# A change to a kernel

A Trainium2 kernel in raw Bass. Each change is traced through the code before it is run; then its result is given, and at the end why.

## The inputs

From the reference program:

~~~python
kernel_name = 'mk_gnn_resnorm_d1_gnn_r8_42d599'
_drawn_inputs = setup_inputs
def setup_inputs(seed: int=0):
    np.random.seed(seed)
    _w = jnp.asarray
    def _rec_inputs():
        import jax
        import jax.numpy as jnp
        _gk = jax.random.key(seed)
        x = -0.000202 + 1 * jax.random.normal(jax.random.fold_in(_gk, 1), (6250, 128), jnp.float32)
        src = jax.random.randint(jax.random.fold_in(_gk, 2), (100000,), 0, 6250, jnp.int32)
        dst = jnp.minimum((6250 * jax.random.uniform(jax.random.fold_in(_gk, 3), (100000,)) ** 2.0).astype(jnp.int32), 49999)
        _o = jnp.argsort(dst, stable=True)
        src = src[_o]
        dst = dst[_o]
        return (x, src, dst)
    x, src, dst = _rec_inputs()
    def _L0_gnn_setup():
        import jax, jax.numpy as jnp
        import numpy as np
        N_NODES = 6250
        N_EDGES = 100000
        NODE_DIM = 128
        HIDDEN = 256
        def _glorot(key, shape):
            fan_in, fan_out = (shape[0], shape[1])
            lim = np.sqrt(6.0 / (fan_in + fan_out)).astype(np.float32)
            return jax.random.uniform(key, shape, jnp.float32, -lim, lim)
        key = jax.random.key(seed)
        ks = jax.random.split(key, 12)
        node_features = jax.random.normal(ks[0], (N_NODES, NODE_DIM), jnp.float32)
        edge_index = jax.random.randint(ks[1], (2, N_EDGES), 0, N_NODES, jnp.int64)
        return {'node_features': node_features, 'edge_index': edge_index, 'Wm1': _glorot(ks[2], (2 * NODE_DIM, HIDDEN)), 'bm1': jnp.zeros((HIDDEN,), jnp.float32), 'Wm2': _glorot(ks[3], (HIDDEN, HIDDEN)), 'bm2': jnp.zeros((HIDDEN,), jnp.float32), 'Wm3': _glorot(ks[4], (HIDDEN, NODE_DIM)), 'bm3': jnp.zeros((NODE_DIM,), jnp.float32), 'Wn1': _glorot(ks[5], (2 * NODE_DIM, HIDDEN)), 'bn1': jnp.zeros((HIDDEN,), jnp.float32), 'Wn2': _glorot(ks[6], (HIDDEN, NODE_DIM)), 'bn2': jnp.zeros((NODE_DIM,), jnp.float32)}
    _L0_gnn_all = _L0_gnn_setup()
    _L0_gnn_in = {k: v for k, v in _L0_gnn_all.items() if k in ('Wm1', 'bm1', 'Wm2', 'bm2', 'Wm3', 'bm3', 'Wn1', 'bn1', 'Wn2', 'bn2')}
    del _L0_gnn_all
    return {'x': x, 'src': src, 'dst': dst, 'L0_gnn_Wm1': _L0_gnn_in['Wm1'], 'L0_gnn_bm1': _L0_gnn_in['bm1'], 'L0_gnn_Wm2': _L0_gnn_in['Wm2'], 'L0_gnn_bm2': _L0_gnn_in['bm2'], 'L0_gnn_Wm3': _L0_gnn_in['Wm3'], 'L0_gnn_bm3': _L0_gnn_in['bm3'], 'L0_gnn_Wn1': _L0_gnn_in['Wn1'], 'L0_gnn_bn1': _L0_gnn_in['bn1'], 'L0_gnn_Wn2': _L0_gnn_in['Wn2'], 'L0_gnn_bn2': _L0_gnn_in['bn2']}
def setup_inputs(seed=0):
    import zlib
    import numpy as np
    out = dict(_drawn_inputs(seed))
    spreads = {'L0_gnn_bm1': (0.0, 0.79),
     'L0_gnn_bm2': (0.0, 0.382),
     'L0_gnn_bm3': (0.0, 0.382),
     'L0_gnn_bn1': (0.0, 0.1),
     'L0_gnn_bn2': (0.0, 0.1)}
    factors = {}
    for name, (base, spread) in spreads.items():
        noise = np.random.default_rng([zlib.crc32(name.encode()), seed]).standard_normal(out[name].shape)
        drawn = base * np.exp(spread * noise) if base else spread * noise
        out[name] = jnp.asarray(drawn.astype(out[name].dtype))
    for name, factor in factors.items():
        out[name] = (out[name] * factor).astype(out[name].dtype)
    return out
~~~

## The kernel

This version passes the check below. Parts that the changes do not touch are left out, as marked.

~~~python
from contextlib import ExitStack
import numpy as np
import concourse.bass as bass
from concourse import mybir
F32 = mybir.dt.float32
F32R = mybir.dt.float32r
I32 = mybir.dt.int32
I16 = mybir.dt.int16
ALU = mybir.AluOpType
ACT = mybir.ActivationFunctionType
AX = mybir.AxisListType
P = 128
TB = 2
EB = TB * P
U = 4
R = 4
RB = 4
RC = 2
AHEAD = 2
BACK = 5
LAG = AHEAD + 1
XB = 7
XA = 5
SPAN = 64
STRIDE = 96
QUARTER = 32
EPS = 1e-5
WHY = "worked out from nodes' numbers"
def gnn_layer(nc, x, src, dst, Wm1, bm1, Wm2, bm2, Wm3, bm3, Wn1, bn1, Wn2, bn2, out):
    N, D = x.shape
    (E,) = src.shape
    H = Wm1.shape[1]
    KH = H // P
    NW = -(-N // P)
    NLAST = N - (NW - 1) * P
    NBE = -(-E // EB)
    NB = -(-NBE // U) * U
    GR = 4
    BG = NB // GR
    NI = NB // U
    PAD_DST = NW * P - 1
    GW = 4
    NG = -(-NW // GW)
    HC = H + 2
    NFE = (NW * P - 1) // SPAN
    assert D == P and H == 2 * P and BG <= P and NI >= 5 and BACK == U + 1 and NW >= 4 and NW * P > N
    assert NW % GW == 1
    assert NG >= 11 and NW <= 64 and NFE < 128 and U == R and U % RB == 0 and U == 2 * RC
    a_table = nc.dram_tensor("a_table", [NW * P, H], F32, kind="Internal").ap()
    b_table = nc.dram_tensor("b_table", [(NW * P + SPAN) * 2, H], F32, kind="Internal").ap()
    rel_dram = nc.dram_tensor("rel_dram", [NB, EB], I16, kind="Internal").ap()
    mm_dram = nc.dram_tensor("mm_dram", [NB, 2], I32, kind="Internal").ap()
    with ExitStack() as ctx:
        def sb(name, shape, dt):
            return ctx.enter_context(nc.sbuf_tensor(name, shape, dt))
        def sem(name):
            return ctx.enter_context(nc.semaphore(name))
        f_x = sb("f_x", [P, NW, D], F32)
        agg = sb("agg", [P, (NW + 1) * HC], F32)
        iota16 = sb("iota16", [P, TB, P], I16)
        node_half_i = sb("node_half_i", [P, NFE + 1], I32)
        node_half = sb("node_half", [P, NFE + 1], F32)
        first_node = sb("first_node", [P, NW], F32)
        from_quarter = sb("from_quarter", [P, P // QUARTER], F32)
        to_quarter = sb("to_quarter", [P, P // QUARTER], F32)
        src_idx = sb("src_idx", [P, NB * TB], I32)
        dst_col = sb("dst_col", [P, NB * TB], F32)
        words_sp = sb("words_sp", [1, NB], I32)
        words_act = sb("words_act", [1, NB + 2 * U], I32)
        words_pe = sb("words_pe", [1, NB + 2 * U], I32)
        words_dve = sb("words_dve", [1, NB + 2 * U], I32)
        flags_act = sb("flags_act", [1, NI], I32)
        w2 = sb("w2", [P, 2, KH, H], F32R)
        b2_bc = sb("b2_bc", [P, TB, H], F32)
        b3_rows = sb("b3_rows", [P, H], F32R)
        bn2_rows = sb("bn2_rows", [P, D], F32R)
# ... lines 77 to 86 left out
        onehot = sb("onehot", [P, U + 1, TB, P], F32R)
# ... lines 88 to 90 left out
        FAR = 2
        FURTHER = U
        WORK = 11910
        work = sb("work", [P, WORK], F32)
        bank = [ctx.enter_context(nc.psum_tensor(f"bank{i}", [P, 512], F32)) for i in range(4)]
        sums = ctx.enter_context(nc.psum_tensor("sums", [P, 1024], F32))
        bank += [sums[:, 0:512], sums[:, 512:1024]]
        bank += [ctx.enter_context(nc.psum_tensor(f"bank{i}", [P, 512], F32)) for i in range(6, 8)]
        SUM = 4
        H2 = (2, 3, 6, 7)
        wab = h1[:, 0, :, :]
        b1_bc = rel[:, :, :].rearrange("p c e -> p (c e)").bitcast(F32)[:, 0:H]
# ... lines 103 to 106 left out
        x_parts += [[b_win[:, 2 * a:2 * a + 2, :] for a in range(2)]]
        assert XB == len(x_parts)
        wna = onehot_t[:, 0:2, :]
        class Carve:
            def __init__(self, region, limit):
                self.region, self.at, self.limit = region, 0, limit
            def __call__(self, *shape):
                cols = int(np.prod(shape))
                v = self.region[:, self.at:self.at + cols]
                self.at += cols
                assert self.at <= self.limit, self.at
                if len(shape) == 2:
                    return v.rearrange("p (a b) -> p a b", a=shape[0])
                if len(shape) == 3:
                    return v.rearrange("p (a b c) -> p a b c", a=shape[0], b=shape[1])
                if len(shape) == 4:
                    return v.rearrange("p (a b c d) -> p a b c d", a=shape[0], b=shape[1], c=shape[2])
                return v
        carve = Carve(a_edge[:, :, :].rearrange("p a h -> p (a h)"), R * TB * H)
        edges_in = carve(2 * GR * EB).bitcast(I32)
        carve = Carve(work, WORK)
        hx_more = carve(NW * P)
        a_out = carve(2, GW, H)
        b_out = [v.rearrange("p (w a h) -> p w a h", w=GW, a=2) for v in (
# ... lines 131 to 137 left out
        b3_hi, b3_lo = carve(H), carve(H)
        carve = Carve(agg, NW * HC)
        row_quarter = carve(NB).bitcast(I32)
        row_third = carve(NB).bitcast(I32)
# ... lines 142 to 162 left out
        carve = Carve(work, WORK)
        hx = [f_x[:, :, :].rearrange("p w d -> p (w d)"), carve(NW * P)]
        x_res = carve(3, GW, D)
        f_cnt, f_rec = carve(2, GW), carve(2, GW)
# ... lines 167 to 172 left out
        F_ROW, F_UPD = 5, 4
        F_HID = ((2, 3), (6, 7))
# ... lines 175 to 212 left out
        s_xz = sem("s_last_x_zeroed")
        s_xt = sem("s_x_transposed")
        s_xh = sem("s_x_hi")
        s_xl = sem("s_x_lo")
        s_pa = sem("s_a_product")
        s_pb = sem("s_b_product")
        s_ac = sem("s_a_copied")
        s_as = [sem(f"s_a_stored{k}") for k in range(2)]
        s_bh = sem("s_b_hi")
        s_bl = sem("s_b_lo")
        s_bs = [sem(f"s_b_stored{k}") for k in range(3)]
        s_hx = sem("s_hx_product")
        s_hxa = sem("s_hx_copied")
        s_bz = sem("s_b_end_stored")
        s_zero = sem("s_agg_zeroed")
        s_g = [sem(f"s_gathered{k}") for k in range(R)]
        s_rc = [sem(f"s_rel_loaded{c}") for c in range(RC)]
        s_bw = [sem(f"s_b_win_loaded{c}") for c in range(RB)]
        s_bf = sem("s_b_far_loaded")
        s_ot = [sem(f"s_onehot_t_made{k}") for k in range(U)]
        s_otf = sem("s_far_onehot_t_made")
        s_ex = sem("s_expanded")
        s_exf = sem("s_far_expanded")
        s_h1h = sem("s_h1_hi")
        s_h1l = [sem(f"s_h1_lo{k}") for k in range(U)]
        s_w2 = sem("s_last_h2_product")
        s_bits = sem("s_banks_written")
        s_sz = sem("s_sum_bank_zeroed")
        s_h2h = sem("s_h2_hi")
        s_h2l = [sem(f"s_h2_lo{k}") for k in range(U)]
        s_ohm = sem("s_further_onehot_made")
        s_mask = sem("s_quarter_masks")
        s_wrap = sem("s_edges_wrapped")
        s_sg = sem("s_last_segments_summed")
        s_sgm = sem("s_further_segments_summed")
        s_add = sem("s_sums_added")
        s_fw = sem("s_wn2_loaded")
        s_xr = [sem(f"s_x_again_loaded{k}") for k in range(3)]
        s_f1 = sem("s_count_clamped")
        s_f2 = sem("s_count_inverted")
        s_fm = sem("s_mean")
        s_fmt = sem("s_mean_transposed")
        s_fc = sem("s_features_copied")
        s_fse = sem("s_hx_in_bank")
        s_flo = sem("s_features_lo")
        s_fnb = sem("s_shift_made")
        s_frz = sem("s_mask_rows_zeroed")
        s_fr = sem("s_mask_row")
        s_fh = sem("s_hidden_product")
# ... lines 262 to 271 left out
        def size(g):
            return min(GW, NW - g * GW) if 0 <= g < NG else 0
        def node_rows(table, g, each=1):
            n = size(g)
            return table[g * GW * P * each:(g * GW + n) * P * each, :].rearrange("(p n) c -> p (n c)", n=n * each)
        def columns(at, n):
            return at if n == GW else at[:, 0, 0:n * P]
        def in_pairs(at, n):
            return at[:, 0:n * P].rearrange("p (q c) -> p q c", q=2) if n == GW else at[:, 0:n * P]
        def x_part(g, a):
            return columns(x_parts[g % XB][a], size(g))
        def x_part_of(g, a, w):
            return x_parts[g % XB][a][:, w // 2, w % 2 * P:(w % 2 + 1) * P]
        def b_groups(g):
            return [NG - 2, NG - 1] if g == NG else [g - 1] if 1 <= g < NG - 1 else []
        TWICE = (XA, XA + 3)
        def x_groups(g):
            done = max(g - XA, 0) + sum(XA <= t < g for t in TWICE)
            return list(range(done, NG if g == NG else min(done + 1 + (g in TWICE), NG))) if g >= XA else []
        X_LAST = [NG - 1, NG - 2, NG - 3]
        assert x_groups(NG) == sorted(X_LAST) and all(g >= XB + x for x in range(NG - 3) for g in (XB + x,)
                                                      if x not in x_groups(g))
        X_ORDER = [k for k in range(NG - 3)] + X_LAST
        def x_banks(k):
            return (2, 3) if k == NG - 2 else (6, 7)
        def x_nth(k):
            return X_ORDER.index(k) + 1
        BOTH = (NG - 4) // 3 * 3
        def b_at(g):
            return g % 3 if g < BOTH else (g - BOTH) % 2
        def b_uses(k, g):
            return sum(b_at(j) == k for j in range(g))
        def by_nodes(at, g, w):
            n = size(g)
            return at[:, 0:n * P].rearrange("p (w j a) -> p j a w", w=n, j=n)[:, w, :, :] if n == GW \
                else at[:, 0:P]
        def pair(g, q):
            return 2 * g + q + 1
        def f_hid(g, h):
            at = g * GW * HC + h * size(g) * P
            return agg[:, at:at + size(g) * P]
        def by_dve(g):
            return g >= NG - 4
        def f_y(g):
            return hx[0][:, g * GW * P:(g * GW + size(g)) * P]
        def f_out(g):
            return hx[1][:, g * GW * P:(g * GW + size(g)) * P].rearrange("p (w d) -> p w d", d=D)
        def bodies(e, body):
            body(0)
            body(1)
            with nc.Fori(2, NI - 1, engines=bass.OrderedEngineSet([e.engine]), head_slot={e.engine: 0}) as i:
                body(i)
            body(NI - 1)
        def there(i, k):
            return not isinstance(i, int) or 0 <= U * i + k < NBE
        def among_last(i, k, n):
            return isinstance(i, int) and U * i + k >= NBE - n
        def nth_last(i, k, n):
            return U * i + k - (NBE - n) + 1
        def steps(i, back=BACK):
            return range(U + back) if isinstance(i, int) and i == NI - 1 else range(U)
        def words_of(i, back=BACK):
            return -(-len(steps(i, back)) // U) * U
        def nth(i, k, each=1):
            return i * each + k // U * each + each
        def load_words(e, words, first, n, top):
            return nc.values_load_multi_w_load_instructions(
                words[0:1, bass.ds(first, n)], engines=[e.engine], min_val=0, max_val=top,
                skip_runtime_bounds_check_because=WHY)[1]
        def within(v, low, top):
            return nc.s_assert_within(v, low, top, skip_runtime_bounds_check_because=WHY)
        ACT_TOP = PAD_DST + 2**13 * NFE
        PE_TOP = NFE + 128 * (NW - 1) + 2**13
        DVE_TOP = 255 + 256 + 512 * NFE + 2**16 * (NW - 1) + 2**22
        assert NW * P // QUARTER <= 256
        full = E // EB
        assert (GR - 1) * BG <= full
        loads = []
        for n in range(2):
# ... lines 351 to 356 left out
        NPAIR = pair(NG - 1, (size(NG - 1) + 1) // 2 - 1)
        block = ctx.enter_context(nc.Block())
        @block.sync
        def _(sp):
            def load_x(g):
                if g < NG - 1:
                    sp.dma_start(f_x[:, g * GW:(g + 1) * GW, :].rearrange("p n d -> p (n d)"), node_rows(x, g)
                                 ).then_inc(s_x[g], 16)
                else:
                    sp.wait_ge(s_xz, 1)
                    sp.dma_start(f_x[0:NLAST, NW - 1, :], x[N - NLAST:N, :]).then_inc(s_x[g], 16)
            load_x(0)
            sp.dma_start(w_stage[:, 0:2 * H].rearrange("p (k h) -> p k h", k=2),
# ... lines 370 to 390 left out
            for t in range(TB):
                sp.dma_start(b2_bc[:, t, :], bm2.partition_broadcast(P)).then_inc(s_b2, 16)
            sp.dma_start(w3[:, :, :], Wm3.rearrange("(k p) d -> p k d", p=P)).then_inc(s_w3, 16)
            for k in range(2):
# ... lines 395 to 399 left out
            def last_pair(g):
                return pair(g, (size(g) + 1) // 2 - 1)
# ... lines 402 to 431 left out
            def body(i):
                first = load_words(sp, words_sp, i * U, U, PAD_DST)
                for k in range(U):
                    if there(i, k - RB):
                        sp.wait_ge(s_ex, i * U + (k - RB + (2 if k % 2 == 0 else 1)))
                    if k % 2 == 0:
                        sp.dma_start(rel[:, k // 2, :].rearrange("p (b e) -> p b e", b=2),
                                     rel_dram[bass.ds(i * U + k, 2), :].partition_broadcast(P)
                                     ).then_inc(s_rc[k // 2], 16)
                    if there(i, k):
                        sp.dma_start(b_win[:, k % RB, :].bitcast(F32),
                                     b_table[bass.ds(first[k] * 2, P), :]).then_inc(s_bw[k % RB], 16)
            bodies(sp, body)
            def load_x_again(g):
                if g < NG - 1:
                    sp.dma_start(x_res[:, g % 3, :, :].rearrange("p n d -> p (n d)"), node_rows(x, g)
                                 ).then_inc(s_xr[g % 3], 16)
                else:
                    sp.dma_start(x_res[0:NLAST, g % 3, 0, :], x[N - NLAST:N, :]).then_inc(s_xr[g % 3], 16)
# ... lines 451 to 464 left out
        def _(pool):
# ... lines 466 to 470 left out
            pool.memset(edges_in[:, (2 * GR - 1) * EB:2 * GR * EB], 0).then_inc(s_pad, 1)
            pool.memset(f_x[:, NW - 1, :], 0.0).then_inc(s_xz, 1)
            pool.memset(ones2[:, :].bitcast(F32), 0.0).then_inc(s_zeros, 1)
            for rows in (b3_rows, bn2_rows):
# ... lines 475 to 478 left out
            pool.iota(node_half_i[:, :], pattern=[[P, NFE + 1]], base=0, channel_multiplier=1,
                      allow_small_or_imprecise_dtypes=True).then_inc(s_const, 1)
            pool.iota(first_node[:, :], pattern=[[P, NW]], base=0, channel_multiplier=0,
                      allow_small_or_imprecise_dtypes=True).then_inc(s_const, 1)
            pool.iota(iota16[:, :, :], pattern=[[0, TB], [1, P]], base=0, channel_multiplier=0,
# ... lines 484 to 514 left out
            for b in range(NBE):
                if b >= R:
                    pool.wait_ge(s_ex, b - R + 1)
                for t in range(TB):
                    pool.indirect_dma_start(a_edge[:, b % R * TB + t, :], None, a_table,
                                            bass.IndirectOffsetOnAxis(ap=src_idx[:, b * TB + t:b * TB + t + 1],
                                                                      axis=0)
                                            ).then_inc(s_g[b % R], 16)
            pool.wait_ge(s_w2, LAG)
            for k in range(2):
                pool.memset(f_row[k].bitcast(F32), 0.0).then_inc(s_frz, 1)
        @block.scalar
        def _(act):
            act.wait_ge(s_w, 16)
            act.copy(wab[:, 0, :], w_stage[:, 0:2 * H]).then_inc(s_hi, 1)
            def edge_columns(n, col):
                for g in range(GR):
                    act.wait_ge(s_et, n * GR + g // 2 * 2 + 2)
                    act.copy(col[:, g * BG * TB:(g + 1) * BG * TB].rearrange("p (b t) -> p t b", t=TB),
                             bank[6 + g // 2][:, g % 2 * TB * BG:(g % 2 + 1) * TB * BG]
                             .rearrange("p (t b) -> p t b", t=TB)).then_inc(s_ec, 1)
            def b_hi(k):
                n = size(k)
                for q in range((n + 1) // 2):
                    m = min(n - 2 * q, 2)
                    act.wait_ge(s_pb, pair(k, q))
                    if q == 0 and b_uses(b_at(k), k):
                        act.wait_ge(s_bs[b_at(k)], 16 * b_uses(b_at(k), k))
                    if q == 0 and k == 2:
                        act.wait_ge(s_efs, 1)
                        act.wait_ge(s_efd, 1)
                        act.wait_ge(s_wrap, 1)
                    act.copy(b_out[b_at(k)][:, 2 * q:2 * q + m, 0, :],
                             bank[4 + q][:, 0:m * H].rearrange("p (w h) -> p w h", h=H)).then_inc(s_bh, 1)
            def copy_hx(k):
                n = size(k)
                act.wait_ge(s_hx, x_nth(k))
                for h, to in enumerate((hx[0], hx_more)):
                    act.activation(to[:, k * GW * P:(k * GW + n) * P], bank[x_banks(k)[h]][:, 0:n * P],
                                   ACT.Identity, bias=bn1_col[:, h:h + 1]).then_inc(s_hxa, 1)
            for g in range(NG + 1):
                n = size(g)
                if n:
                    act.wait_ge(s_xt, g + 1)
                    if g >= XB:
                        act.wait_ge(s_hx, g - XB + 1)
                    act.copy(x_part(g, 0), in_pairs(bank[g % 2], n)).then_inc(s_xh, 1)
                if g == 3:
                    act.wait_ge(s_wn, 16)
                    act.copy(wna[:, 0, :], wn1[:, 0, :]).then_inc(s_hi, 1)
                if g == 4:
                    edge_columns(0, src_idx)
                if g == 5:
                    act.wait_ge(s_w2in, 16)
                    act.copy(w2[:, 0, :, :].rearrange("p k h -> p (k h)"), w_stage[:, 2 * H:4 * H]
                             ).then_inc(s_hi, 1)
                    act.wait_ge(s_rows, 16)
                    act.copy(rows_hi[0:2, :].bitcast(F32R), rows_in[0:2, :]).then_inc(s_hi, 1)
                    act.wait_ge(s_bn1, 16 * KH)
                if g == 7:
                    edge_columns(1, dst_col)
                if g < NG:
                    for k in x_groups(g)[0:1]:
                        copy_hx(k)
                for k in b_groups(g):
                    b_hi(k)
                if g < NG:
                    for k in x_groups(g)[1:2]:
                        copy_hx(k)
            for k in X_LAST:
                copy_hx(k)
            act.wait_ge(s_b2, 32)
            act.wait_ge(s_hxa, 2 * NG)
            act.wait_ge(s_fl, 1)
            more = act.alloc_register("far_rows_act")
            act.reg_mov(more, 1)
            def load_far(word):
                with act.If(word > 2**13 - 1):
                    with act.Fori(1, within(word >> 13, 1, NFE) + 1) as j:
                        act.wait_ge(s_exf, more)
                        act.reg_add(more, more, 1)
                        node = within((word & (2**13 - 1)) + j * SPAN, 0, NW * P)
                        act.dma_start(b_far[:, :].bitcast(F32), b_table[bass.ds(node * 2, P), :]
                                      ).then_inc(s_bf, 16)
            def put_b2(k):
                act.copy(bank[H2[k % U]][:, :], b2_bc[:, :, :].rearrange("p t h -> p (t h)"))
            def body(i):
                if isinstance(i, int) and i == 0:
                    load_far(load_words(act, words_act, 0, 1, ACT_TOP)[0])
                far = load_words(act, flags_act, i, 1, NFE)[0]
                for k in steps(i):
                    if there(i, k):
                        if isinstance(i, int) and U * i + k < LAG:
                            put_b2(k)
                        act.wait_ge(s_ex, i * U + (k + 1))
                        act.activation(h1[:, k % U, 0, :], bank[k % 2][:, :], ACT.Relu).then_inc(s_h1h, 1)
                        if there(i, k - U):
                            act.wait_ge(s_h2l[k % U], nth(i, k - U))
                        if not isinstance(i, int) or U * i + k >= LAG:
                            put_b2(k)
                    if there(i, k - LAG):
                        if among_last(i, k - LAG, LAG):
                            act.wait_ge(s_w2, nth_last(i, k - LAG, LAG))
                        act.activation(h2_hi[:, (k - LAG) % U, :, 0:H],
                                       bank[H2[(k - LAG) % U]][:, :].rearrange("p (t h) -> p t h", t=TB),
                                       ACT.Relu).then_inc(s_h2h, 1)
                    if there(i, k) and there(i, k + 1):
                        with act.If(far > 0):
                            load_far(load_words(act, words_act, i * U + (k + 1), 1, ACT_TOP)[0])
            bodies(act, body)
            def put_hx(g):
                for h in range(KH):
                    act.copy(bank[F_HID[g % 2][h]][:, 0:size(g) * P],
                             hx[h][:, g * GW * P:(g * GW + size(g)) * P]).then_inc(s_fse, 1)
            act.wait_ge(s_hxa, 2 * NG)
            act.wait_ge(s_fm, 1)
            put_hx(0)
            for g in range(NG + 4):
                n = size(g)
                if n:
# ... lines 635 to 637 left out
                    for h in range(KH):
                        act.copy(f_feat[:, g % 2, h, 0:n * P], bank[h][:, 0:n * P]).then_inc(s_fc, 1)
                    if g == 0:
                        act.wait_ge(s_frz, 2)
                    act.copy(f_row[g % 2][0:2, 0:n * P], bank[F_ROW][0:2, 0:n * P]).then_inc(s_fr, 1)
                n = size(g - 1)
                if n:
# ... lines 645 to 652 left out
                n, k = size(g - 4), (g - 4) % 2
                if n and not by_dve(g - 4):
                    act.wait_ge(s_fnb, g - 3)
                    for w in range(n):
# ... lines 657 to 664 left out
        def _(dve):
# ... lines 666 to 668 left out
            def make_bn2_rows():
                dve.wait_ge(s_const, 8)
                dve.wait_ge(s_hi, 4)
                dve.tensor_tensor(rows_lo[0:2, :], rows_in[0:2, :], rows_hi[0:2, :], ALU.subtract
                                  ).then_inc(s_lo, 1)
                dve.wait_ge(s_lo, 1)
                dve.tensor_scalar(rows_hi[0:2, :], rows_hi[0:2, :], ident[0:2, 0:1], None, ALU.mult
                                  ).then_inc(s_lo, 1)
                dve.wait_ge(s_lo, 2)
                dve.scalar_tensor_tensor(bn2_rows[0:2, :], rows_lo[0:2, :], ident[0:2, 1:2], rows_hi[0:2, :],
                                         ALU.mult, ALU.add).then_inc(s_split, 1)
            def half_nodes():
                dve.tensor_single_scalar(node_half_i[:, :], node_half_i[:, :], 1, ALU.arith_shift_right
                                         ).then_inc(s_half, 1)
                dve.wait_ge(s_half, 1)
                dve.tensor_copy(node_half[:, :], node_half_i[:, :]).then_inc(s_half, 1)
            def split_w2():
                dve.wait_ge(s_hi, 3)
                dve.tensor_tensor(w2[:, 1, :, :].rearrange("p k h -> p (k h)"), w_stage[:, 2 * H:4 * H],
                                  w2[:, 0, :, :].rearrange("p k h -> p (k h)").bitcast(F32), ALU.subtract
                                  ).then_inc(s_w2s, 1)
            dst_f = edges_f[0:BG, 0:GR, :]
            def first_and_last():
                dve.wait_ge(s_efd, 1)
                dve.tensor_single_scalar(dst_place[0:BG, :, :].rearrange("p g e -> p (g e)"),
                                         edges_in[0:BG, 0:GR * EB], P - 1, ALU.bitwise_and).then_inc(s_wrap, 1)
                for n, op in enumerate((ALU.min, ALU.max)):
                    dve.tensor_reduce(minmax[0:BG, n:2 * GR:2], dst_f, AX.X, op).then_inc(s_mm, 1)
# ... lines 697 to 725 left out
            def copy_w3_t():
                dve.wait_ge(s_w3t, 1)
                dve.tensor_copy(w3_t[:, :], bank[0][:, 0:KH * P]).then_inc(s_w3c, 1)
# ... lines 729 to 746 left out
            def ranges_and_spans():
                dve.wait_ge(s_row, 16)
                dve.tensor_single_scalar(row_quarter[0:1, :], lowest, 5, ALU.arith_shift_right).then_inc(s_rw, 1)
                dve.tensor_copy(words_sp[0:1, :], lowest).then_inc(s_rw, 1)
                dve.tensor_tensor(far, highest, lowest, ALU.subtract).then_inc(s_rw, 1)
                dve.wait_ge(s_rw, 3)
                dve.tensor_scalar(row_third[0:1, :], row_quarter[0:1, :], 171.0, None, ALU.mult).then_inc(s_rw, 1)
                dve.tensor_single_scalar(far, far, 6, ALU.arith_shift_right).then_inc(s_rw, 1)
                dve.wait_ge(s_rw, 5)
                dve.tensor_single_scalar(row_third[0:1, :], row_third[0:1, :], 9, ALU.arith_shift_right
                                         ).then_inc(s_rw, 1)
# ... lines 758 to 793 left out
            def flags_of_bodies():
                dve.tensor_reduce(flags_act[0:1, :], row_far[0:1, 1:1 + NB].rearrange("p (b u) -> p b u", u=U), AX.X,
                                  ALU.max).then_inc(s_fl, 1)
            for g in range(NG + 1):
# ... lines 798 to 825 left out
                for q in range((n + 1) // 2):
                    m = min(n - 2 * q, 2)
                    dve.wait_ge(s_pa, pair(k, q))
                    if k == 0 and q == 0:
                        dve.wait_ge(s_b1, 16)
                    if k >= 2 and q == 0:
                        dve.wait_ge(s_as[k % 2], k // 2 * 16)
                    dve.tensor_tensor(a_out[:, k % 2, 2 * q:2 * q + m, :],
# ... lines 834 to 867 left out
            dve.reg_mov(left, 0)
            def make_onehot_t(i, k):
                at = k % 2 * EB
                if k % 2 == 0:
                    dve.wait_ge(s_rc[k // 2 % RC], nth(i, k, 16))
                dve.wait_ge(s_bw[k % RB], nth(i, k, 16))
                dve.wait_ge(s_g[k % R], nth(i, k, 16 * TB))
                dve.tensor_scalar(onehot_t[:, k % 2, :], rel[:, k // 2 % RC, at:at + EB],
                                  node_half[:, 0:1], None, ALU.is_equal).then_inc(s_ot[k % U], 1)
            def make_far_onehot_t(k, j):
                dve.wait_ge(s_exf, far_t)
                dve.reg_add(far_t, far_t, 1)
                at = k % 2 * EB
                dve.tensor_scalar(onehot_t[:, FAR, :], rel[:, k // 2 % RC, at:at + EB],
                                  node_half[:, bass.ds(j, 1)], None, ALU.is_equal).then_inc(s_otf, 1)
            def far_onehots_t(k, word):
                with dve.Fori(1, within((word >> 9) & 127, 1, NFE) + 1) as j:
                    make_far_onehot_t(k, j)
            def make_onehot(slot, i, k, w):
                return dve.scalar_tensor_tensor(
                    onehot[:, slot, :, :], iota16[:, :, :], first_node[:, bass.ds(w, 1)],
                    dst_col[:, bass.ds(i * (U * TB) + k * TB, TB)].unsqueeze(2).to_broadcast([P, TB, P]),
                    ALU.add, ALU.is_equal)
            def make_further_onehot(i, k, j):
                dve.wait_ge(s_sgm, more)
                dve.reg_add(more, more, 1)
                make_onehot(FURTHER, i, k, j).then_inc(s_ohm, 1)
            def bank_at(which):
                return sums[:, bass.ds(within(dve.snap(which), 0, 512), HC)]
            def half_of(which, start, j, half):
                quarter = within(start & 3, 0, 3)
                w = within((start >> 2) + j, 0, NW - 1)
                mask = (from_quarter, to_quarter)[half]
                return agg[:, bass.ds((w + half) * HC, HC)], bank_at(which), mask[:, bass.ds(quarter, 1)]
            def add_half(in_agg, at, mask):
                return dve.scalar_tensor_tensor(in_agg, at, mask, in_agg, ALU.mult, ALU.add)
            def end_range(i, k, word):
                start = word & 255
                dve.reg_mov(left, start)
                first = half_of(own, start, 0, 0)
                if among_last(i, k, BACK + 1):
                    dve.wait_ge(s_sg, nth_last(i, k, BACK + 1))
                dve.wait_ge(s_add, added)
                add_half(*first)
                further = (word >> 16) & 63
                with dve.If(further > 0):
                    add_half(*half_of(own, start, 0, 1)).then_inc(s_add, 1)
                    dve.reg_add(added, added, 1)
                    with dve.Fori(1, within(further, 1, NW - 1) + 1) as j:
                        make_further_onehot(i, k, j)
                        halves = [half_of(other, start, j, half) for half in range(2)]
# ... lines 919 to 922 left out
                        dve.reg_add(added, added, 1)
                dve.reg_mov(swap, own)
                dve.reg_mov(own, other)
                dve.reg_mov(other, swap)
            def end_second_half():
                add_half(*half_of(other, within(dve.snap(left), 0, 255), 0, 1)).then_inc(s_add, 1)
                dve.reg_add(added, added, 1)
            dve.nop().then_inc(s_add, 1)
            def body(i):
                words = load_words(dve, words_dve, i * U, words_of(i, BACK + 2), DVE_TOP)
                if isinstance(i, int) and i == 0:
                    make_onehot_t(0, 0)
                    make_onehot_t(0, 1)
                    word = load_words(dve, words_act, 0, 1, ACT_TOP)[0]
                    with dve.If(word > 2**13 - 1):
                        with dve.Fori(1, within(word >> 13, 1, NFE) + 1) as j:
                            make_far_onehot_t(0, j)
                for k in steps(i, BACK + 2):
                    word = words[k]
                    if there(i, k):
                        dve.wait_ge(s_h1h, i * U + (k + 1))
                        dve.scalar_tensor_tensor(h1[:, k % U, 1, :], bank[k % 2][:, :], 0.0,
                                                 h1[:, k % U, 0, :].bitcast(F32), ALU.max, ALU.subtract
                                                 ).then_inc(s_h1l[k % U], 1)
                    if there(i, k - LAG):
                        j = (k - LAG) % U
                        make_onehot(j, i, k - LAG, 0)
                        dve.wait_ge(s_h2h, i * U + (k - LAG + 1))
                        dve.scalar_tensor_tensor(h2_lo[:, j, :, :],
                                                 bank[H2[j]][:, :].rearrange("p (t h) -> p t h", t=TB),
                                                 0.0, h2_hi[:, j, :, 0:H].bitcast(F32),
                                                 ALU.max, ALU.subtract).then_inc(s_h2l[j], 1)
                    if there(i, k + 2):
                        make_onehot_t(i, k + 2)
                    with dve.If(word > 2**8 - 1):
                        if there(i, k - BACK - 2):
                            with dve.If(word > 2**22 - 1):
                                end_second_half()
                        if there(i, k - BACK - 1):
                            with dve.If((word & 2**8) > 0):
                                end_range(i, k - BACK - 1, word)
                        if there(i, k) and there(i, k + 1):
                            with dve.If((word & (127 * 2**9)) > 0):
                                far_onehots_t(k + 1, word)
            bodies(dve, body)
            dve.wait_ge(s_add, added)
            agg3 = agg[:, :].rearrange("p (w c) -> p w c", c=HC)
            def reciprocal_counts(g):
                n, k = size(g), g % 2
                dve.tensor_scalar(f_cnt[:, k, 0:n], agg3[:, g * GW:g * GW + n, H:H + 1]
                                  .rearrange("p w o -> p (w o)"), 1.0, None, ALU.max).then_inc(s_f1, 1)
                dve.wait_ge(s_f1, g + 1)
                dve.reciprocal(f_rec[:, k, 0:n], f_cnt[:, k, 0:n]).then_inc(s_f2, 1)
            def means(g):
                n, k = size(g), g % 2
                for j in range(n):
                    dve.tensor_scalar(f_mean[:, k, j, :], agg[:, (g * GW + j) * HC:(g * GW + j + 1) * HC],
                                      f_rec[:, k, j:j + 1], None, ALU.mult).then_inc(s_fm, 1)
# ... lines 981 to 983 left out
            for g in range(NG + 4):
# ... lines 985 to 1010 left out
                if n:
                    for h in range(KH):
                        dve.wait_ge(s_fc, 2 * g + h + 1)
                        if g >= 2 and h == 0:
                            dve.wait_ge(s_fh, g - 1)
                        dve.tensor_tensor(f_feat_lo[:, k, h, 0:n * P], bank[h][:, 0:n * P],
# ... lines 1017 to 1031 left out
        def _(pe):
            pe.wait_ge(s_const, 1)
            def edge_transposes(n):
                for g in range(GR):
                    for t in range(TB):
                        rows = edges_f[0:BG, GR + g, :] if n == 0 else rel_win[0:BG, g, :]
                        at = (g % 2 * TB + t) * BG
                        ins = pe.transpose(bank[6 + g // 2][:, at:at + BG], rows[:, t * P:(t + 1) * P],
                                           ident[0:BG, 0:BG])
                    ins.then_inc(s_et, 1)
            def products(to, k, q, c):
                m = min(size(k) - 2 * q, 2)
                for w in range(m):
                    for n_, (xp, a) in enumerate(((0, 0), (0, 1), (1, 0))):
                        ins = pe.matmul(to[:, w * H:(w + 1) * H], x_part_of(k, xp, 2 * q + w),
                                        wab[:, a, c * H:(c + 1) * H], start=(w == 0 and n_ == 0), stop=(n_ == 2),
                                        skip_group_check=True)
                return ins
            def x_product(k):
                n = size(k)
                if k in X_LAST[1:]:
                    pe.wait_ge(s_hxa, 2 * (x_nth(k) - 2))
                elif k:
                    pe.wait_ge(s_hxa, 2 * (x_nth(k) - 1))
                for h in range(KH):
                    for n_, (xp, a) in enumerate(((0, 0), (0, 1), (1, 0))):
                        ins = pe.matmul(in_pairs(bank[x_banks(k)[h]], n), wna[:, a, h * P:(h + 1) * P], x_part(k, xp),
                                        start=(n_ == 0), stop=(n_ == 2))
                ins.then_inc(s_hx, 1)
# ... lines 1061 to 1140 left out
            def expand(rows, hot, k):
                for h in range(KH):
                    ins = pe.matmul(bank[k % 2][:, h * EB:(h + 1) * EB], rows[:, h * P:(h + 1) * P], hot,
                                    start=False, stop=True, skip_group_check=True)
                return ins
            def expand_far(k):
                pe.reg_add(far_e, far_e, 1)
                pe.wait_ge(s_otf, far_e)
                pe.reg_add(far_b, far_b, 16)
                pe.wait_ge(s_bf, far_b)
                expand(b_far[:, :], onehot_t[:, FAR, :], k).then_inc(s_exf, 1)
            def bank_at(which):
                return sums[:, bass.ds(within(pe.snap(which), 0, 512), 512)]
            def first_sum(to, slot, k, start):
                return pe.matmul(to[:, 0:HC], onehot[:, slot, 0, :], h2_hi[:, k % U, 0, :], start=start,
                                 stop=False, skip_group_check=True)
            def other_sums(to, slot, k):
                pe.matmul(to[:, 0:H], onehot[:, slot, 0, :], h2_lo[:, k % U, 0, :], start=False, stop=False,
                          skip_group_check=True)
                pe.matmul(to[:, 0:HC], onehot[:, slot, 1, :], h2_hi[:, k % U, 1, :], start=False, stop=False,
                          skip_group_check=True)
                return pe.matmul(to[:, 0:H], onehot[:, slot, 1, :], h2_lo[:, k % U, 1, :], start=False, stop=True,
                                 skip_group_check=True)
            def sum_further(k):
                pe.reg_add(more, more, 1)
                pe.reg_add(ended, ended, 1)
                pe.wait_ge(s_ohm, more)
                first_sum(bank_at(other), FURTHER, k, True)
                other_sums(bank_at(other), FURTHER, k).then_inc(s_sgm, 1)
            def sum_all_further(k, word):
                further = (word >> 7) & 63
                with pe.If(further > 0):
                    with pe.Fori(1, within(further, 1, NW - 1) + 1):
                        sum_further(k)
                    pe.reg_add(settled, ended, 1)
                    pe.wait_ge(s_add, settled)
            def begin_range(k):
                pe.wait_ge(s_add, ended)
                pe.reg_add(ended, ended, 1)
                pe.reg_mov(own, other)
                pe.reg_sub(other, both, own)
                first_sum(bank_at(own), k % U, k, True)
            def body(i):
                words = load_words(pe, words_pe, i * U, words_of(i, BACK + 1), PE_TOP)
                for k in steps(i, BACK + 1):
                    word = words[k]
                    if there(i, k):
                        pe.wait_ge(s_ot[k % U], nth(i, k))
                        for t in range(TB):
                            for h in range(KH):
                                ins = pe.matmul(bank[k % 2][:, h * EB + t * P:h * EB + (t + 1) * P],
                                                a_edge[:, k % R * TB + t, h * P:(h + 1) * P], ident[:, :],
                                                start=(t == 0 and h == 0), stop=False, is_transpose=True,
                                                skip_group_check=True)
                        spans = word & 127
                        with pe.If(spans > 0):
                            with pe.Fori(1, within(spans, 1, NFE) + 1):
                                expand_far(k)
                        expand(b_win[:, k % RB, :], onehot_t[:, k % 2, :], k).then_inc(s_ex, 1)
                    if there(i, k - BACK):
                        if isinstance(i, int) and U * i + k == BACK:
                            pe.wait_ge(s_sz, 1)
                        if not there(i, k):
                            pe.wait_ge(s_h2l[(k - BACK) % U], nth(i, k - BACK))
                        if there(i, k - BACK - 1):
                            with pe.If(word > 2**13 - 1):
                                sum_all_further(k - BACK - 1, word)
                                begin_range(k - BACK)
                            with pe.If(word < 2**13):
                                first_sum(bank_at(own), (k - BACK) % U, k - BACK, False)
                        else:
                            first_sum(bank_at(own), (k - BACK) % U, k - BACK, False)
                        ins = other_sums(bank_at(own), (k - BACK) % U, k - BACK)
                        if among_last(i, k - BACK, BACK + 1):
                            ins.then_inc(s_sg, 1)
                    elif there(i, k - BACK - 1):
                        sum_all_further(k - BACK - 1, word)
                    if there(i, k - AHEAD):
                        j = (k - AHEAD) % U
                        if not there(i, k):
                            pe.wait_ge(s_h1l[j], nth(i, k - AHEAD))
                        for t in range(TB):
                            to = bank[H2[j]][:, t * H:(t + 1) * H]
                            for a, b in ((0, 0), (0, 1), (1, 0)):
                                for h in range(KH):
                                    ins = pe.matmul(to, h1[:, j, a, h * EB + t * P:h * EB + (t + 1) * P],
                                                    w2[:, b, h, :], start=False, stop=(a == 1 and h == KH - 1),
                                                    skip_group_check=True)
                        if among_last(i, k - AHEAD, LAG):
                            ins.then_inc(s_w2, 1)
            bodies(pe, body)
            pe.wait_ge(s_fw, 16)
            for g in range(NG + 2):
                n, k = size(g), g % 2
                if n:
                    if g >= 1:
                        pe.wait_ge(s_flo, 2 * g)
                        pe.wait_ge(s_fr, g)
                    for w in range(n):
                        pe.wait_ge(s_fm, g * GW + w + 1)
                        for h in range(KH):
                            pe.transpose(by_nodes(bank[h], g, w), f_mean[:, k, w, h * P:(h + 1) * P], ident[:, :])
                        ins = pe.transpose(by_nodes(bank[F_ROW][0:2, :], g, w), f_mean[:, k, w, H:HC], ident[:, :])
                    ins.then_inc(s_fmt, 1)
                j = 1 - k
                n = size(g - 1) * P
                if n:
# ... lines 1248 to 1250 left out
                    for h in range(KH):
# ... lines 1252 to 1254 left out
                        for c in range(KH):
                            for n_, (a, feat) in enumerate(((0, f_feat), (1, f_feat), (0, f_feat_lo))):
                                ins = pe.matmul(to, wc[:, a, c, h * P:(h + 1) * P], feat[:, j, c, 0:n], start=False,
                                                stop=(c == KH - 1 and n_ == 2), skip_group_check=True)
                    ins.then_inc(s_fh, 1)
                n = size(g - 2)
# ... lines 1261 to 1272 left out
_INS = ["x", "src", "dst"] + ["L0_gnn_" + n for n in
                              ("Wm1", "bm1", "Wm2", "bm2", "Wm3", "bm3", "Wn1", "bn1", "Wn2", "bn2")]
def kernel(**inputs):
# ... lines 1276 to 1280 left out
    for name in _INS:
        a = np.ascontiguousarray(inputs[name])
        arrays[f"in_{name}"] = a
        args.append(nc.dram_tensor(f"in_{name}", a.shape, mybir.dt.from_np(a.dtype), kind="ExternalInput").ap())
    shape = inputs["x"].shape
    args.append(nc.dram_tensor("out_0", shape, F32, kind="ExternalOutput").ap())
# ... lines 1287 to 1290 left out
~~~

## The check

Each version is built for the chip and then run in the instruction-level simulator with its race detector on. The run must end, and the outputs must be finite and agree with the reference within bounds. A version can fail by a data race, a semaphore race, a deadlock, NaN or inf, wrong values, a read of memory that it has not written, or a refusal by the build. The simulator fills memory that was never written with NaN and refuses most reads of bytes that still belong to an earlier tile.

## Change 1, to the kernel above

~~~diff
--- before.py
+++ after.py
@@ -17,7 +17,7 @@
 RB = 4
 RC = 2
 AHEAD = 2
-BACK = 5
+BACK = 6
 LAG = AHEAD + 1
 XB = 7
 XA = 5
@@ -43,7 +43,7 @@
     NG = -(-NW // GW)
     HC = H + 2
     NFE = (NW * P - 1) // SPAN
-    assert D == P and H == 2 * P and BG <= P and NI >= 5 and BACK == U + 1 and NW >= 4 and NW * P > N
+    assert D == P and H == 2 * P and BG <= P and NI >= 5 and BACK == U + 2 and NW >= 4 and NW * P > N
     assert NW % GW == 1
     assert NG >= 11 and NW <= 64 and NFE < 128 and U == R and U % RB == 0 and U == 2 * RC
     a_table = nc.dram_tensor("a_table", [NW * P, H], F32, kind="Internal").ap()
@@ -234,6 +234,7 @@
         s_ex = sem("s_expanded")
         s_exf = sem("s_far_expanded")
         s_h1h = sem("s_h1_hi")
+        s_bias = sem("s_bias_in_bank")
         s_h1l = [sem(f"s_h1_lo{k}") for k in range(U)]
         s_w2 = sem("s_last_h2_product")
         s_bits = sem("s_banks_written")
@@ -597,7 +598,7 @@
                         act.dma_start(b_far[:, :].bitcast(F32), b_table[bass.ds(node * 2, P), :]
                                       ).then_inc(s_bf, 16)
             def put_b2(k):
-                act.copy(bank[H2[k % U]][:, :], b2_bc[:, :, :].rearrange("p t h -> p (t h)"))
+                act.copy(bank[H2[k % U]][:, :], b2_bc[:, :, :].rearrange("p t h -> p (t h)")).then_inc(s_bias, 1)
             def body(i):
                 if isinstance(i, int) and i == 0:
                     load_far(load_words(act, words_act, 0, 1, ACT_TOP)[0])
@@ -944,6 +945,9 @@
                         dve.scalar_tensor_tensor(h1[:, k % U, 1, :], bank[k % 2][:, :], 0.0,
                                                  h1[:, k % U, 0, :].bitcast(F32), ALU.max, ALU.subtract
                                                  ).then_inc(s_h1l[k % U], 1)
+                        if there(i, k + 2):
+                            dve.wait_ge(s_bias, i * U + (k + 1))
+                            make_onehot_t(i, k + 2)
                     if there(i, k - LAG):
                         j = (k - LAG) % U
                         make_onehot(j, i, k - LAG, 0)
@@ -952,8 +956,6 @@
                                                  bank[H2[j]][:, :].rearrange("p (t h) -> p t h", t=TB),
                                                  0.0, h2_hi[:, j, :, 0:H].bitcast(F32),
                                                  ALU.max, ALU.subtract).then_inc(s_h2l[j], 1)
-                    if there(i, k + 2):
-                        make_onehot_t(i, k + 2)
                     with dve.If(word > 2**8 - 1):
                         if there(i, k - BACK - 2):
                             with dve.If(word > 2**22 - 1):
@@ -1219,6 +1221,7 @@
                         j = (k - AHEAD) % U
                         if not there(i, k):
                             pe.wait_ge(s_h1l[j], nth(i, k - AHEAD))
+                            pe.wait_ge(s_bias, U * i + (k - AHEAD + 1))
                         for t in range(TB):
                             to = bank[H2[j]][:, t * H:(t + 1) * H]
                             for a, b in ((0, 0), (0, 1), (1, 0)):
~~~

### Trace

1. Hunks in order.
 - `BACK` goes 5 to 6. It sets which block's sums PE and DVE handle at a step, the `steps` and `words_of` lengths, and the `s_sg` counts.
 - The assert becomes `BACK == U + 2`.
 - Semaphore `s_bias` is new.
 - `put_b2` (ACT, banks 2, 3, 6, 7) increments `s_bias`.
 - On DVE, `make_onehot_t(i, k + 2)` moves ahead of the `LAG` part, behind a wait on `s_bias`.
 - The old call after `h2_lo` is removed.
 - The PE tail gains a wait on `s_bias` before the h2 products.

2. Sizes. E = 100000 and EB = 256 give NBE = 391, NB = 392, NI = 98. The last body starts at block 388. DVE runs U + 8 = 12 steps there and loads 12 words, 388..399, from a row of NB + 8 = 400. PE runs 11 steps and also loads 12 words. The assert holds, since 6 = 4 + 2. How `whole_words` places the bits is left out and is not guessed at.

3. Does PE still see `h2_lo` in mid-loop? At PE step m it waits `s_ot[m%4]` for block m, made in DVE step m-2. The call now sits before that step's `h2_lo` of m-5, so the newest covered block is m-6, written in DVE step m-3. PE now sums exactly m-6. `make_onehot` of m-6 is earlier in the same DVE step. The read side is covered.

4. Do the h2 products at PE step m still find bias in the bank? They use block m-2. The DVE wait `s_bias >= i * U + (k + 1)` at step m-2 needs m-1 increments, which means `put_b2` of blocks 0..m-2. The `h1_lo` of m-2 is issued before `make_onehot_t` on the strict FIFO DVE queue, as before. In the tail PE waits explicitly: block 389 needs 390 and block 390 needs 391, while `put_b2` runs 391 times in all. The values match.

5. Can the new wait hang? `put_b2(k)` waits for `s_h2l` of block k-4, which DVE issues in step k-1. DVE waits for the bias only in step k. For k = 0..2 no `s_h2l` wait stands before `put_b2`. `make_onehot_t(k+2)` needs the gather for k+2, which needs `s_ex >= k-1`; `rel` and `b_win` need no later expansion than block k. No cycle appears.

6. `onehot_t` slot k%2 is rewritten for k+2 after `s_h1h >= k+1`. That follows `s_ex >= k+1`, hence the expansion of block k that read the slot. This closes.

7. Now the write side of the four-slot rings, in mid-loop. Block m-3 reuses the slot of block m-7 in `h2_hi`, `h2_lo` and `onehot`. ACT writes `h2_hi` at step m after `s_ex >= m+1`. PE did the sums of m-7 in step m-1, before that expansion, and MATMULs complete in program order (the Trainium skill's TensorE page). DVE has `s_h1h >= m+1` at the head of step m, so the ordinary sums are safe, now with no step to spare.

8. What about `sum_all_further(k - BACK - 1, word)`? PE runs it in step m for block m-7, after incrementing `s_ex` to m+1. ACT may by then be writing block m-3 into the same `h2_hi` slot. Nothing printed orders these two. It needs `further > 0`, a block spanning another window. The densest spread is about 8 edges per node at the high end, so 256 edges cover about 32 nodes; these inputs probably never take that branch.

9. The tail has no such escape. ACT at 391 writes `h2_hi` of 388 over 384 after `s_w2 >= 1`. That increment comes from the products of 388 in PE step 390, after that step's sums of 384. The same holds at 392 (389 over 385) and 393 (390 over 386). `h2_hi` closes.

10. `onehot` in the tail. At DVE step 391, k = 3 and `there(i, k)` is false, so the `s_h1h` wait is skipped. The first instruction of the step is `make_onehot(j, i, k - LAG, 0)` for block 388, j = 0; the `s_h2h` wait comes after it. Slot 0 still holds block 384, and PE reads it in step 390 by `first_sum` and `other_sums` of block 390 - 6 = 384. That happens after the `s_ex` increment to 391. Has DVE waited for those reads?

11. DVE's waits in step 390 are `s_h1h >= 391`, which rests on `s_ex >= 391`, and `s_h2h >= 388`. The latter is ACT's `h2_hi` of block 387, still in ACT step 390 and free of any `s_w2` wait. Both can pass before PE's sums of 384. There is no `make_onehot_t` there, since block 392 does not exist. A possible `end_range(383)` waits `s_sg` only from block 384 on (`among_last` with 7), and its `s_add` wait counts DVE's own additions and the initial nop. So DVE can overwrite `onehot[:, 0]` while PE reads it.

12. Was that pair ordered before? With `BACK` 5, PE summed 384 in step 389, ahead of the expansion of 390, so `s_h1h >= 391` covered it. At the new step 392, block 389 over 385 is covered: `s_h2h >= 389` from step 391 needs `s_w2 >= 1`, but PE sums 385 in step 391, later than that increment. Correcting the first half of that sentence: this pair is open too, and so is 390 over 386 at step 393, which has only `s_w2 >= 2` behind it.

13. Bank additions: DVE step m ends the range of m-7, whose sums finished in PE step m-1 and are covered by `s_h1h`; in the tail `s_sg` starts at 384. Those hold.

14. Weighing: no refusal, hang or semaphore fault appears. The ring write of step 10 does not depend on a data branch. The forecast is a data race on `onehot` slot 0, DVE's one-hot of block 388 against PE's sums of block 384, reported by the race detector in the last body. The further-window race of step 8 ranks behind it as dependent on the inputs.

Verdict before the run: it fails with a data race (chance of passing: 5 in 100).

### Result

The version failed with a data race.

~~~text
RaceCondition: Single-core race (core 0)
WRITE(onehot) without proper synchronization with prior op READ(onehot) which is PE instruction #8983, but this WRITE is only synchronized with PE instructions through #8981.
Prior Instruction I-9553 :  PE Matmult out=[dt.float32@sums_set:R[PE_tmp_9551][[1024, 128], [1, 256]]] in=[dt.float32r@h2_lo_set:[[2048, 128], [1, 256]], dt.float32r@onehot_set:[[1280, 128], [1, 128]]] start_tensor_calc=False stop_tensor_calc=False tile_size=(128, 128) tile_position=(0, 0) 
Current Instruction I-6268 : DVE TensorScalarPtr out=[dt.float32r@onehot_set:[[1280, 128], [1, 256]]] in=[dt.int16@iota16_set:[[256, 128], [1, 256]], dt.float32@first_node_set:[[49, 128], [1, 1]], dt.float32@dst_col_set+776:[[784, 128], [1, 2], [0, 128]]] op0=AluOpType.add reverse0=False op1=AluOpType.is_equal reverse1=False apply_transpose=False is_tensor_scalar_addr=False is_scalar_tensor_tensor=True is_tensor_tensor_scan=False negate_second_output=False 
~~~

## Trying a fix

Steps 10 to 12 found this. PE instruction #8983, Matmult I-9553, is the last read of `onehot` slot 0 for block 384; DVE's I-6268 writes it for block 388 (`dst_col_set+776` is 388 * TB), synchronized only through #8981. Blocks 389 and 390 need the same wait, and step 8's further sums share the slot-reuse fault.

~~~diff
--- before.py
+++ after.py
@@ -243,4 +243,5 @@
         s_h2l = [sem(f"s_h2_lo{k}") for k in range(U)]
         s_ohm = sem("s_further_onehot_made")
+        s_free = sem("s_slot_reused")
         s_mask = sem("s_quarter_masks")
         s_wrap = sem("s_edges_wrapped")
@@ -617,4 +618,5 @@
                         if among_last(i, k - LAG, LAG):
                             act.wait_ge(s_w2, nth_last(i, k - LAG, LAG))
+                        act.wait_ge(s_free, i * U + (k - LAG + 1))
                         act.activation(h2_hi[:, (k - LAG) % U, :, 0:H],
                                        bank[H2[(k - LAG) % U]][:, :].rearrange("p (t h) -> p t h", t=TB),
@@ -949,7 +951,17 @@
                             dve.wait_ge(s_bias, i * U + (k + 1))
                             make_onehot_t(i, k + 2)
+                    if there(i, k - BACK - 2) or there(i, k - BACK - 1):
+                        with dve.If(word > 2**8 - 1):
+                            if there(i, k - BACK - 2):
+                                with dve.If(word > 2**22 - 1):
+                                    end_second_half()
+                            if there(i, k - BACK - 1):
+                                with dve.If((word & 2**8) > 0):
+                                    end_range(i, k - BACK - 1, word)
                     if there(i, k - LAG):
                         j = (k - LAG) % U
-                        make_onehot(j, i, k - LAG, 0)
+                        if not there(i, k):
+                            dve.wait_ge(s_sg, nth_last(i, k - LAG - U, BACK + 1))
+                        make_onehot(j, i, k - LAG, 0).then_inc(s_free, 1)
                         dve.wait_ge(s_h2h, i * U + (k - LAG + 1))
                         dve.scalar_tensor_tensor(h2_lo[:, j, :, :],
@@ -957,14 +969,7 @@
                                                  0.0, h2_hi[:, j, :, 0:H].bitcast(F32),
                                                  ALU.max, ALU.subtract).then_inc(s_h2l[j], 1)
-                    with dve.If(word > 2**8 - 1):
-                        if there(i, k - BACK - 2):
-                            with dve.If(word > 2**22 - 1):
-                                end_second_half()
-                        if there(i, k - BACK - 1):
-                            with dve.If((word & 2**8) > 0):
-                                end_range(i, k - BACK - 1, word)
-                        if there(i, k) and there(i, k + 1):
-                            with dve.If((word & (127 * 2**9)) > 0):
-                                far_onehots_t(k + 1, word)
+                    if there(i, k) and there(i, k + 1):
+                        with dve.If((word & (127 * 2**9)) > 0):
+                            far_onehots_t(k + 1, word)
             bodies(dve, body)
             dve.wait_ge(s_add, added)
~~~

Blocks 388 to 390 wait for `s_sg` 1 to 3, the finished sums of 384 to 386. Range ends now precede slot reuse, and `s_free` holds ACT's `h2_hi` behind them. PE step 391 needs DVE only through step 391, so no cycle appears; the far loop stays last because ACT serves it after `h2_hi`. Risks are the semaphore total, the reordered branches and left-out waits on `s_sgm`. A clean run is likelier than not. Chance of passing: 82 in 100.

The patched version passed the check.

The run confirms that the tail race is gone; it was not run on a chip. "the last read of `onehot` slot 0" is false: it is the first matmul of `other_sums`, and two later ones read the slot's other half. The patch cures the fault. The reordered range ends and `s_free` cost ACT's freedom to write `h2_hi` early; no run tested them alone, and they rest on left-out lines of `end_range`.

## Why change 1 failed

With `BACK` = 5 the sums of block 384 ran in PE step 389, before the expansion of block 390, so `s_h1h` ≥ 391 covered the rewrite of their slot. The rule is in the code and in the overview of the Trainium skill: engines run in parallel, ordered only by semaphores, and unsynced access to the same memory is a hazard.

On a chip. A chip could be harmed when DVE runs ahead (not run).

The trace in hindsight. The forecast was right, and by the real cause, which steps 10 and 11 name. The open pairs of step 12, 389 over 385 and 390 over 386, are closed by the same wait on `s_sg`.

Step 8 is false in "Nothing printed orders these two". In the failing version PE's further sum waits `s_ohm`, which DVE raises in `end_range` of step m, after `s_h2h` ≥ m-2 and after writing `onehot` and `h2_lo` of block m-3. The overwrite is ordered before the read: the sum would use the wrong block's data, so step 14's "further-window race" is false too.

The patched version puts `end_range` ahead of those writes and holds `h2_hi` behind `s_free`. Its pass does not show that this path ran.

Step 8's word "densest" is wrong: `dst` is drawn as 6250 times a squared uniform, so about 8 edges per node at the high end is the sparsest density, which is the case its argument needs. The figures of 8 edges and 32 nodes hold. The argument stayed an estimate.

To carry over. When a pipeline distance grows over rings of unchanged depth, recheck each slot's rewrite in the drain steps, where a guard such as `there(i, k)` drops the wait that covered it in mid-loop. Check conditional late readers of the same slot as well.
